# A change to a kernel

A Trainium2 kernel in raw Bass. Each change is traced through the code before it is run; then its result is given, and at the end why.

## The inputs

From the reference program:

~~~python
kernel_name = 'mk_gnn_resnorm_d2_gnn_r32_842d1d'
~~~

The reference program's inputs, by name, type and shape:

~~~text
x: float32 [3125, 16]
src: int32 [103125]
dst: int32 [103125]
edge_attr_8: float32 [103125, 8]
L0_gnn_W1: float32 [8, 64]
L0_gnn_b1: float32 [64]
L0_gnn_W2: float32 [64, 256]
L0_gnn_b2: float32 [256]
L0_gnn_root: float32 [16, 16]
L0_gnn_bias: float32 [16]
L0_gnn_ln_w: float32 [16]
L0_gnn_ln_b: float32 [16]
L1_gnn_eps1: float32 []
L1_gnn_w1a: float32 [16, 16]
L1_gnn_b1a: float32 [16]
L1_gnn_w1b: float32 [16, 16]
L1_gnn_b1b: float32 [16]
L1_gnn_eps2: float32 []
L1_gnn_w2a: float32 [16, 16]
L1_gnn_b2a: float32 [16]
L1_gnn_w2b: float32 [16, 16]
L1_gnn_b2b: float32 [16]
~~~

## The kernel

This version passes the check below. Parts that the changes do not touch are left out, as marked.

~~~python
import concourse.bass as bass
from concourse import mybir
from contextlib import ExitStack
NODES, F, EDGES = 3125, 16, 103125
EDGE_F, HIDDEN = 8, 64
P = 128
H = P // F
L = -(-NODES // H)
LP = L + L % 2
TILES = 8
UNIT = 2 * TILES
UNITS = -(-EDGES // (P * UNIT))
GROUPS = 2 * UNITS
WINDOW = P // 2
DMA_CONV, DMA_GIN = 12, 6
# ... lines 16 to 30 stand in the diff
    ctx = ExitStack()
    with ctx:
        def sb(name, shape, dt):
            return ctx.enter_context(nc.sbuf_tensor(name, shape, dt))
        def ps(name, shape, dt=f32):
            return ctx.enter_context(nc.psum_tensor(name, shape, dt))
        def sem(name):
            return ctx.enter_context(nc.semaphore(name))
# ... lines 39 to 41 left out
        def scope():
            stack = ctx.enter_context(ExitStack())
            return stack, lambda name, shape, dt: stack.enter_context(nc.sbuf_tensor(name, shape, dt))
        stack, early = scope()
        ids_all_sb = early("ids_all_sb", [P, GROUPS, 2 * TILES], i32)
        src_rows_sb = early("src_rows_sb", [GROUPS, P * TILES], i32)
        src_l_rows = early("src_l_rows", [GROUPS, P * TILES], f16)
# ... lines 49 to 61 stand in the diff
        picked = sb("picked", [P, ONEHOT, H, F], f32)
        w1_sb = sb("w1_sb", [2 * EDGE_F, P], f32)
        b1_sb = sb("b1_sb", [P, 1], f32)
# ... lines 65 to 74 left out
        iota_l = sb("iota_l", [P, LP], f16)
        slot_iota_sb = sb("slot_iota_sb", [P, WINDOW * UNIT], f16)
# ... lines 77 to 83 stand in the diff
        ea_sb = [sb(f"ea{s}", [2 * EDGE_F, 2, P * TILES // 2], f32) for s in range(2)]
        hid_sb = [sb(f"hid{s}", [P, 2, P * TILES // 2], f32) for s in range(2)]
        rows = [sb(f"rows{s}", [P, UNIT, 2 * F], f32) for s in range(2)]
# ... lines 87 to 90 left out
        dst_hf = sb("dst_hf", [P, TILES], f32)
        dst_lf = sb("dst_lf", [P, TILES], f32)
# ... lines 93 to 112 stand in the diff
        table_rest = sb("table_rest", [P, P], bf16)
        parts = [sb(f"parts{s}", [P, UNIT, SPLITS * F + 2], bf16) for s in range(2)]
        dst_hot = [sb(f"dst_hot{s}", [P, WINDOW, UNIT], bf16) for s in range(2)]
        sums = sb("sums", [P, UNITS, SPLITS * F + 1], f32)
# ... lines 117 to 127 left out
        y = sb("y", [P, 4 * H, F], f32)
        y2 = sb("y2", [P, 4 * H, F], f32)
# ... lines 130 to 136 stand in the diff
            return 7 * s if e.mlp else 2 + 3 * s
        consts_in = sem("consts_in")
        x_in = sem("x_in")
        ids_all_in = sem("ids_all_in")
        src_rows_in = sem("src_rows_in")
        consts_ready = sem("consts_ready")
        table_in = sem("table_in")
        v_done = sem("v_done")
        a_done = sem("a_done")
# ... lines 146 to 149 left out
        span_sum = sem("span_sum")
        form_known = sem("form_known")
        src_l_ready = sem("src_l_ready")
        l_rows_in = sem("l_rows_in")
        hot_steps = sem("hot_steps")
        slot_hots = sem("slot_hots")
        sums_done = [sem(f"sums_done{k}") for k in range(3)]
        class Local:
            def __init__(self, name, mlp, by_dma, summed):
# ... lines 159 to 162 left out
                self.rows_in = [sem(f"{name}_rows_in{s}") for s in range(2)]
                self.rows_used = sem(f"{name}_rows_used")
                self.turns = sem(f"{name}_turns")
                self.src_hots = [sem(f"{name}_src_hots{s}") for s in range(2)]
                self.gathered = [sem(f"{name}_gathered{s}") for s in range(2)]
                self.picks = [sem(f"{name}_picks{s}") for s in range(2)]
                self.chain = sem(f"{name}_chain")
# ... lines 170 to 177 left out
                self.stored = sem(f"{name}_stored")
                self.table = sem(f"{name}_table")
# ... lines 180 to 187 stand in the diff
                    self.silu = [sem(f"{name}_silu{s}") for s in range(2)]
                    self.we_made = [sem(f"{name}_we_made{b}") for b in range(2)]
# ... lines 190 to 207 left out
        def pairs(eng, step, first=0, last=GROUPS // 2):
            with eng.Fori(first, last) as i:
                for s in range(2):
                    step(2 * i + s, i, s)
# ... lines 212 to 235 left out
        @block.sync
        def _(sp):
# ... lines 238 to 243 stand in the diff
                sp.dma_start(x_row[0:n, c // P, :, :], x_rows[c:c + n, :].rearrange("l (h f) -> l h f", f=F)).then_inc(x_in, 16)
# ... lines 245 to 252 stand in the diff
            sp.wait_ge(src_l_ready, 1)
            sp.dma_start(l_rows.rearrange("u (g n) -> (u g) n", g=2), src_l_rows[:, :]).then_inc(l_rows_in, 16)
            learn_form(sp)
            def write_table(table, rows, done):
                sp.wait_ge(v_done, done)
                for c, n in CHUNKS:
                    sp.dma_start(table.rearrange("(l h) f -> l (h f)", h=H)[c:c + n, :],
                                 rows[0:n, c // P, :]).then_inc(table_in, 16)
            def feed(e, table=()):
                if table:
                    write_table(*table)
                def load(g, i, s, fresh=False):
                    if not fresh:
                        sp.wait_ge(e.rows_in[s], 16 * TILES * i)
                        sp.wait_ge(e.ids_used[s], i)
                    sp.dma_start(ids_sb[s][:, 0, :], ids[bass.ds(g, 1), :, :].rearrange("o p n -> p (o n)")).then_inc(e.ids_in[s], 16)
                    if e.mlp:
                        if not fresh:
                            sp.wait_ge(e.silu[s], i)
                        sp.dma_start(ea_sb[s][:, 0, :], edge_attr[bass.ds(g, 1), :, :].rearrange("o k n -> k (o n)")).then_inc(e.ea_in[s], 16)
                for g in range(2):
                    load(g, 0, g, fresh=True)
                pairs(sp, load, first=1)
            def feed_local(e, last=None, table=()):
                def load(u, i, s, fresh=False):
                    if not fresh:
                        sp.wait_ge(e.src_hots[s], i)
                    sp.dma_start(src_l_b[s][:, 0:e.onehot * P],
                                 l_rows[bass.ds(u, 1), e.by_dma * P:].to_broadcast([P, e.onehot * P])).then_inc(e.l_in[s], 16)
                    if not fresh:
                        sp.wait_ge(e.rows_in[s], 16 * e.by_dma * i)
                    sp.dma_start(ids_sb[s][:, :, :], ids[bass.ds(2 * u, 2), :, :].rearrange("g p n -> p g n")).then_inc(e.ids_in[s], 16)
                    if e.mlp:
                        if not fresh:
                            sp.wait_ge(e.silu[s], 2 * i)
                        sp.dma_start(ea_sb[s][:, :, :], edge_attr[bass.ds(2 * u, 2), :, :].rearrange("g k n -> k g n")).then_inc(e.ea_in[s], 16)
                if last:
                    sp.wait_ge(last.summed, 1)
                else:
                    sp.wait_ge(l_rows_in, 16)
                for s in range(2):
                    load(s, 0, s, fresh=True)
                if table:
                    write_table(*table)
                sp.wait_ge(e.table, 1)
                for k in range(SPLITS):
                    sp.dma_start(table_rest[REST * k:REST * k + REST, :], table_parts[0:REST, WHOLE, k, :]).then_inc(e.table_rest, 16)
                pairs(sp, load, first=1, last=UNITS // 2)
# ... lines 301 to 305 left out
            sp.wait_ge(v_done, V["out"])
# ... lines 307 to 309 left out
            for c, n in CHUNKS:
                m = min(n, full - c)
                sp.dma_start(o_flat[c * P:(c + m) * P].rearrange("(l k) -> l k", k=P), y_rows[0:m, c // P, :]).then_inc(out_done, 16)
            tail = (NODES - full * H) * F
            c, m = CHUNKS[-1][0], full - CHUNKS[-1][0]
            sp.dma_start(o_flat[full * P:NODES * F].rearrange("(o k) -> o k", o=1), y_rows[m:m + 1, c // P, 0:tail]).then_inc(out_done, 16)
            sp.wait_ge(out_done, 16 * (len(CHUNKS) + 1))
        @block.gpsimd
        def _(pool):
            learn_form(pool)
            def gather(e, table):
                def step(g, i, s):
# ... lines 322 to 324 left out
                    for t in range(TILES):
# ... lines 326 to 328 left out
                        ).then_inc(e.rows_in[s], 16)
                pairs(pool, step)
            def gather_local(e, table):
                def step(u, i, s, more):
                    pool.wait_ge(e.ids_in[s], 16 * (i + 1))
                    pool.wait_ge(e.rows_used, u + 1)
                    pool.sem_inc(e.turns, 1)
                    for t in range(e.by_dma):
# ... lines 337 to 339 left out
                        ).then_inc(e.rows_in[s], 16)
# ... lines 341 to 347 left out
        def _(pe):
            for e in (lconv, lgin1, lgin2):
# ... lines 350 to 357 stand in the diff
                    pe.sem_inc(conv.we_made[q][s], 1)
            def scatter(e, i, s):
                pe.wait_ge(e.hots[s], i + 1)
                pe.wait_ge(e.spreads[s], i + 1)
                for t in range(TILES):
                    for k in range(SPLITS):
                        mm = pe.matmul(acc[:, 0:L], spread[s][:, k, t, :, :].rearrange("p h f -> p (h f)"),
                                       hot_l[s][:, t, 0:L], start=False, stop=False, skip_group_check=True)
                    if e.mlp:
                        mm = pe.matmul(cnt[0:H, 0:L], hot_h[s][:, t, :], hot_l[s][:, t, 0:L],
# ... lines 368 to 380 stand in the diff
                    pe.matmul(we_ps[:, 2 * q + k, :], ones_sb[:, :], b2_rows[:, :, :].rearrange("p k n -> p (k n)"),
                              start=True, stop=False, skip_group_check=True)
                    mm = pe.matmul(we_ps[:, 2 * q + k, :], hid[:, P * (2 * q + k):P * (2 * q + k) + P], w2_sb[:, :],
                                   start=False, stop=True, skip_group_check=True)
                return mm
            def hidden(g, i, s):
                pe.wait_ge(conv.ea_in[s], 16 * (i + 1))
                pe.wait_ge(conv.hid_read, g + 1)
                pe.matmul(hid_ps, w1_sb[:, :], ea_sb[s][:, 0, :], start=True, stop=True).then_inc(conv.hid_made, 1)
            def edge_weights(g, i, s):
                pe.wait_ge(conv.silu[s], i + 1)
                for q in range(2):
# ... lines 393 to 399 stand in the diff
                pe.wait_ge(e.picks[s], i + 1)
                first = gather_bank(e, s)
                for t in range(e.onehot):
                    dst = bank[:, first + t // 4, P * (t % 4):P * (t % 4) + P]
                    for c in range(WHOLE):
                        for k in range(SPLITS):
                            pe.matmul(dst, src_hot[s][:, c, P * t:P * t + P], table_parts[:, c, k, :],
                                      start=(c == 0 and k == 0), stop=False, skip_group_check=True)
                    mm = pe.matmul(dst, src_hot[s][:, WHOLE, P * t:P * t + P], table_rest[:, :],
                                   start=False, stop=True, skip_group_check=True)
                mm.then_inc(e.gathered[s], 1)
            def sum_unit(e, u, i, s):
                pe.wait_ge(e.part3, u + 2)
                pe.wait_ge(e.dst_hots, u + 1)
                pe.wait_ge(e.stored, u + (2 if e.mlp else 1))
                n = SPLITS * F + (1 if e.mlp else 0)
                for g in range(2):
                    for t in range(TILES):
                        mm = pe.matmul(local_ps(e, s)[WINDOW * g:WINDOW * g + WINDOW, 0:n], dst_hot[s][:, :, TILES * g + t],
                                       parts[s][:, TILES * g + t, 0:n], start=(t == 0), stop=(t == TILES - 1))
                mm.then_inc(e.summed_unit[s], 1)
            def hidden_local(u, i, s, k):
                if k == 0:
                    pe.wait_ge(lconv.ea_in[s], 16 * (i + 1))
                    if not is_first(u):
                        pe.wait_ge(lconv.silu[1 - s], 2 * (i + s))
                else:
                    pe.wait_ge(lconv.silu[s], 2 * i + 1)
                pe.matmul(hid_ps, w1_sb[:, :], ea_sb[s][:, k, :], start=True, stop=True).then_inc(lconv.hid_made, 1)
            def edge_weights_local(u, i, s, quads):
                pe.wait_ge(lconv.silu[s], 2 * i + quads[0] // 2 + 1)
                for q in quads:
                    pe.wait_ge(lconv.we_read[q % 2], 2 * u + q // 2 + 1)
                    weights_of(hid_sb[s][:, q // 2, :], q % 2).then_inc(lconv.we_made[q % 2], 1)
            def local_pass(e):
                pe.wait_ge(e.table_rest, 16 * SPLITS)
                if e.mlp:
                    pe.wait_ge(consts_in, 16 * CONSTANTS)
                for s in range(2):
                    gather_onehot(e, s, 0, s)
                    if e.mlp:
                        for k in range(2):
                            hidden_local(s, 0, s, k)
                if e.mlp:
                    pe.wait_ge(consts_ready, 1)
                    edge_weights_local(0, 0, 0, (0, 1))
                def step(u, i, s, more):
                    if e.mlp:
                        edge_weights_local(u, i, s, (2, 3))
                        if more:
                            edge_weights_local(*next_of(u, i, s), (0, 1))
# ... lines 451 to 454 left out
                    if more == 2:
                        gather_onehot(e, *second_of(u, i, s))
                        if e.mlp:
                            hidden_local(*second_of(u, i, s), 1)
                all_units(pe, step)
# ... lines 460 to 475 stand in the diff
                scatter(conv, i - 1, s)
                edge_weights(g, i, s)
# ... lines 478 to 488 left out
            def cols(dst, weights, src, v):
                pe.wait_ge(v_done, v)
                pe.matmul(dst, weights, src, start=True, stop=True).then_inc(p_done, 1)
            def acols(dst, weights, src, a):
                pe.wait_ge(a_done, a)
                pe.matmul(dst, weights, src, start=True, stop=True).then_inc(p_done, 1)
            def to_rows(dst, src, v):
                pe.wait_ge(v_done, v)
                for c, n in CHUNKS:
                    mm = pe.transpose(dst[0:n, c:c + P], src[:, c:c + n], ident_sb[:, :])
# ... lines 499 to 518 left out
            for c, n in CHUNKS:
                mm = pe.matmul(hid_ps[0:n, c:c + P], tb[:, c:c + n], mat["w2b"], start=True, stop=True)
            mm.then_inc(p_done, 1)
        @block.scalar
        def _(act):
# ... lines 524 to 529 left out
            def silu_local(u, i, s, k):
                act.wait_ge(lconv.hid_made, 2 * u + k + 1)
                act.wait_ge(lconv.we_made[1], 2 * u + 1)
                act.activation(hid_sb[s][:, k, :], hid_ps, ACT.Silu, bias=b1_sb[:, 0:1]).then_inc(lconv.silu[s], 1)
# ... lines 534 to 537 left out
            def local_pass(e):
                def part(n, u, i, s):
                    if n == 0:
                        act.wait_ge(e.values, u + 1)
                        if not e.mlp:
                            act.wait_ge(e.rows_in[s], 16 * e.by_dma * (i + 1))
# ... lines 544 to 548 left out
                    act.activation(parts[s][:, :, n * F:n * F + F], value, ACT.Copy).then_inc((e.part1, e.part2, e.part3)[n], 1)
                def source_distance(u, i, s):
                    act.wait_ge(e.l_in[s], 16 * (i + 1))
                    act.wait_ge(hot_steps, 2 * u + 1)
                    for c in range(WHOLE + 1):
                        ins = act.activation(distance[:, c, :], src_l_b[s][:, 0:e.onehot * P], ACT.Abs, scale=-1.0,
                                             bias=columns_sb[:, c:c + 1])
                    ins.then_inc(hot_steps, 1)
                def source_hots(u, i, s):
                    act.wait_ge(e.gathered[s], i + 1)
                    act.wait_ge(hot_steps, 2 * u + 2)
                    act.activation(src_hot[s][:, :, 0:e.onehot * P], distance[:, :, :], ACT.Relu, scale=-1.0,
                                   bias=col_one).then_inc(e.src_hots[s], 1)
                    act.wait_ge(e.src_hots[s], i + 1)
                    act.sem_inc(hot_steps, 1)
# ... lines 564 to 574 stand in the diff
                    part(2, u, i, s)
                    if not is_first(u):
                        store(e, *last_of(u, i, s))
# ... lines 578 to 593 left out
                    if not is_first(u):
                        store(e, *last_of(u, i, s))
                if not e.mlp:
                    all_units(act, gin_step)
                else:
                    for s in range(2):
                        source_distance(s, 0, s)
                        source_hots(s, 0, s)
                    act.wait_ge(consts_in, 16 * CONSTANTS)
                    for s, k in ((0, 0), (0, 1), (1, 0)):
                        silu_local(s, 0, s, k)
                    act.wait_ge(consts_ready, 1)
                    all_units(act, conv_step)
                    for n in range(SPLITS):
                        part(n, UNITS - 1, UNITS // 2, 0)
                store(e, UNITS - 1, UNITS // 2, 0)
            def silu(g, i, s):
                act.wait_ge(conv.hid_made, g + 1)
                act.wait_ge(conv.we_made[1][s], i + 1)
                act.activation(hid_sb[s][:, 0, :], hid_ps, ACT.Silu, bias=b1_sb[:, 0:1]).then_inc(conv.silu[s], 1)
                act.wait_ge(conv.silu[s], i + 1)
                act.sem_inc(conv.hid_read, 1)
            def general_conv():
                act.wait_ge(consts_in, 16 * CONSTANTS)
                pairs(act, silu)
            in_form(act, lambda: local_pass(lconv), general_conv)
            def one(v, dst, src, fn, **kw):
                act.wait_ge(v_done, v)
                act.activation(dst, src, fn, **kw).then_inc(a_done, 1)
# ... lines 623 to 627 left out
            act.activation(tb[:, :], node_ps[:, 0:L], ACT.Relu, bias=vec["b1a"]).then_inc(a_done, 1)
            act.wait_ge(p_done, PD["gin1_b"])
            act.activation(h1_col[:, :], hid_ps[:, 0:L], ACT.Relu, bias=vec["b1b"]).then_inc(a_done, 1)
# ... lines 631 to 637 left out
        def _(dve):
# ... lines 639 to 646 left out
            for e in (lconv, lgin1, lgin2):
                dve.sem_inc(e.rows_used, 2)
                for s in range(2):
                    dve.sem_inc(e.picks[s], 1)
            for q in range(2):
                dve.sem_inc(lconv.we_read[q], 1)
            steps = {"n": 0}
            def chain(ins):
                steps["n"] += 1
                ins.then_inc(setup, 1)
            def chained():
                dve.wait_ge(setup, steps["n"])
# ... lines 659 to 665 left out
            for s in range(2):
                dve.memset(parts[s][:, :, SPLITS * F:], 1.0)
            chain(dve.memset(y[:, :, :], 0.0))
# ... lines 669 to 682 stand in the diff
            dve.wait_ge(span_sum, 1)
            dve.tensor_scalar(is_local[:, :], node_ps[0:1, 0:1], 0.0, None, ALU.is_equal).then_inc(form_known, 1)
            chained()
# ... lines 686 to 688 left out
            def prepare_b2():
# ... lines 690 to 699 left out
                for k in range(2):
                    chained()
                    ins = dve.scalar_tensor_tensor(b2_rows[0:SPLITS, :, :] if k else b2_left[:, 1, :, :], b2_part[:, k, :, :], keep[k],
# ... lines 703 to 706 left out
            def prepare_general():
                steps["n"] = known
                dve.wait_ge(consts_in, 16 * CONSTANTS)
                prepare_b2()
            def prepare_local():
# ... lines 712 to 722 stand in the diff
                                  iota_h.unsqueeze(1).unsqueeze(1).to_broadcast([P, UNITS, ONEHOT, H]), ALU.is_equal)
# ... lines 724 to 730 stand in the diff
                whole = source.rearrange("p c n -> p (c n)").rearrange("p (c n) -> p c n", n=P)
                left = picked[:, 0:4, :, :].rearrange("p c h f -> p c (h f)")
                at = {"n": 0}
# ... lines 734 to 742 left out
            def source_hots(e, u, i, s, chunks):
                n = e.onehot * P
                for c in chunks:
                    if c == 0:
                        dve.wait_ge(e.l_in[s], 16 * (i + 1))
                        dve.wait_ge(e.gathered[s], i + 1)
                    ins = dve.tensor_scalar(src_hot[s][:, c, 0:n], src_l_b[s][:, 0:n], columns_sb[:, c:c + 1], None, ALU.is_equal)
                    if c == WHOLE:
                        ins.then_inc(e.src_hots[s], 1)
# ... lines 752 to 755 left out
            def local_pass(e, source):
# ... lines 757 to 839 left out
                dve.wait_ge(e.stored, UNITS + 2)
                at = {"n": 0}
                def chain(ins):
                    at["n"] += 1
                    ins.then_inc(e.slots, 1)
                    dve.wait_ge(e.slots, at["n"])
                chain(dve.tensor_tensor(slot_v[:, :, :], sums[:, :, 0:F], sums[:, :, F:2 * F], ALU.add))
                chain(dve.tensor_tensor(slot_v[:, :, :], slot_v[:, :, :], sums[:, :, 2 * F:3 * F], ALU.add))
                chain(dve.tensor_copy(slot_parts[:, :, 0, :], slot_v[:, :, :]))
                chain(dve.tensor_tensor(slot_left[:, :, :], slot_v[:, :, :], slot_parts[:, :, 0, :], ALU.subtract))
# ... lines 850 to 865 stand in the diff
                left1, left2 = rest1[:, 0:TILES, :], rest2[:, 0:TILES, :]
                def step(g, i, s):
                    at = {"n": 0}
                    def chain(ins):
                        at["n"] += 1
                        ins.then_inc(e.vec, 1)
                    def chained(back=0):
                        dve.wait_ge(e.vec, per * g + at["n"] - back)
# ... lines 874 to 881 left out
                    dve.tensor_tensor(hot_h[s][:, :, :], dst_hf[:, :].unsqueeze(2).to_broadcast([P, TILES, H]),
                                      iota_h.unsqueeze(1).to_broadcast([P, TILES, H]), ALU.is_equal).then_inc(e.ids_used[s], 1)
# ... lines 884 to 886 left out
                    dve.wait_ge(e.rows_in[s], 16 * TILES * (i + 1))
# ... lines 888 to 912 left out
                    for k in range(SPLITS):
                        ins = dve.tensor_tensor(spread[s][:, k, :, :, :],
# ... lines 915 to 948 left out
            done(dve.scalar_tensor_tensor(ta[:, :], hid_ps[:, 0:L], vec["bias"], tb[:, :], ALU.add, ALU.add), "conv_out")
# ... lines 950 to 1006 left out
            done(dve.tensor_scalar(red[:, :], red[:, :], 1.0 / F, EPS, ALU.mult, ALU.add), "out_var")
            dve.wait_ge(a_done, A["sqrt"])
# ... lines 1009 to 1015 stand in the diff
A = {"conv_sqrt": 1, "conv_silu": 2, "res1_sqrt": 3, "gin1_mid": 4, "h1": 5, "gin2_mid": 6, "exp": 7, "ln": 8, "sqrt": 9}
PD = {"rep": 1, "root": 2, "x1_row": 7, "gin1_a": 8, "gin1_b": 9, "h1_row": 10, "gin2_a": 11, "logits": 12}
def kernel(**inputs):
# ... lines 1019 to 1025 left out
    x_rows = x_pad.reshape(L, P)
    slots = GROUPS * TILES * P
    src = np.zeros(slots, np.int32)
    dst = np.full(slots, NODES, np.int32)
    src[:EDGES], dst[:EDGES] = a["src"], a["dst"]
    ids = np.concatenate([v.reshape(GROUPS, TILES, P).transpose(0, 2, 1) for v in (src, dst)], axis=2)
# ... lines 1032 to 1037 stand in the diff
        columns[:, c] = c * P + p
    columns[:SPLITS * REST, WHOLE] = WHOLE * P + p[:SPLITS * REST] % REST
    columns[:, WHOLE + 1], columns[:, WHOLE + 2], columns[:, WHOLE + 3] = p % WINDOW, 1.0, 0.0
    attr = np.zeros((slots, EDGE_F), f32)
    attr[:EDGES] = a["edge_attr_8"]
    attr = attr.reshape(GROUPS, 2, 2, 2, P, EDGE_F).transpose(0, 3, 5, 1, 2, 4).reshape(GROUPS, 2 * EDGE_F, 4 * P)
# ... lines 1044 to 1048 left out
    w1 = diagonal(a["L0_gnn_W1"], 2)
    b1 = np.tile(a["L0_gnn_b1"], 2).reshape(P, 1)
    w2 = a["L0_gnn_W2"].reshape(HIDDEN, F, F).transpose(0, 2, 1).reshape(HIDDEN, F * F)
    w2 = diagonal(w2, 2)
    b2 = np.broadcast_to(a["L0_gnn_b2"].reshape(F, F).T.reshape(1, 1, F * F), (SPLITS, 2, F * F))
    mats = {"root": a["L0_gnn_root"], "w1a": a["L1_gnn_w1a"],
            "w1b": a["L1_gnn_w1b"], "w2a": a["L1_gnn_w2a"], "w2b": a["L1_gnn_w2b"],
            "mean": np.full((F, F), 1.0 / F, f32)}
    vecs = {"bias": a["L0_gnn_bias"], "ln_w": a["L0_gnn_ln_w"], "ln_b": a["L0_gnn_ln_b"], "b1a": a["L1_gnn_b1a"],
            "b1b": a["L1_gnn_b1b"], "b2a": a["L1_gnn_b2a"], "eps1": np.full(F, a["L1_gnn_eps1"]),
# ... lines 1059 to 1065 stand in the diff
        "ident": np.eye(P, dtype=f32),
        "iota_cols": np.broadcast_to(np.arange(LP).astype(np.float16), (P, LP)),
        "slot_iota": np.broadcast_to(np.repeat(np.arange(WINDOW), UNIT).astype(np.float16), (P, WINDOW * UNIT)),
# ... lines 1069 to 1078 left out
~~~

## The check

Each version is built for the chip and then run in the instruction-level simulator with its race detector on. The run must end, and the outputs must be finite and agree with the reference within bounds. A version can fail by a data race, a semaphore race, a deadlock, NaN or inf, wrong values, a read of memory that it has not written, or a refusal by the build. The simulator fills memory that was never written with NaN and refuses most reads of bytes that still belong to an earlier tile. The race detector takes semaphore waits and drains, with what follows from them, as order. Queue order serves between TensorE's matmuls and transposes, except in the row-tile case below; on another engine it does not order a compute instruction's write after an earlier compute instruction's read, whatever the distance. It also counts as data races, when nothing orders them, two engines on one PSUM bank and 32-partition quadrant, reads included; two matmuls from different row tiles of one tiling mode into one bank and quadrant; and two Pool instructions in which different Q7 cores both read or both write the same 16 partitions, the cores being counted from each operand's start partition. A wait on an engine's compute instruction covers its earlier compute instructions. Most reads of SBUF or PSUM bytes last written under another tensor's name are refused, padding included.

## Change 1, to the kernel above

~~~diff
--- before.py
+++ after.py
@@ -16,15 +16,21 @@
 ONEHOT = UNIT - DMA_GIN
 WHOLE = L // P
 REST = L - WHOLE * P
-BATCH = 3
+TURN = 3
+TURNS = UNITS // TURN
+TURN_L = L // TURNS
+REACH = 64
+MARGIN = (REACH - TURN_L) // 2
+BANK = 512
 CHUNKS = [(c, min(P, L - c)) for c in range(0, L, P)]
 SPLITS = 3
 VECS = ["bias", "ln_w", "ln_b", "b1a", "b1b", "b2a", "eps1", "eps2"]
 MATS = ["root", "w1a", "w1b", "w2a", "w2b", "mean"]
 EPS = 1e-5
-CONSTANTS = 13
-assert UNITS % 2 == 1 and UNITS % BATCH == 0 and SPLITS * REST <= P
-def gnn_kernel(nc, x_rows, x_cols, ids, ids_all, src_rows, bases, slot_bases, edge_attr, w1, b1, w2, b2, mats, vecs,
+CONSTANTS = 11
+assert UNITS % 2 == 1 and UNITS == TURN * TURNS and L == TURN_L * TURNS and SPLITS * REST <= P
+assert REACH == WINDOW and TURN_L * (TURNS - 1) + REACH <= BANK
+def gnn_kernel(nc, x_rows, x_cols, ids, ids_all, src_rows, bases, slot_bases, first_cols, edge_attr, w1, b1, w2, b2, mats, vecs,
                b2b_row, ident, iota_cols, slot_iota, columns, out):
     f32, bf16, f16, i32 = mybir.dt.float32, mybir.dt.bfloat16, mybir.dt.float16, mybir.dt.int32
     ALU, ACT, AX = mybir.AluOpType, mybir.ActivationFunctionType, mybir.AxisListType
@@ -49,13 +55,15 @@
         src_h_sb = early("src_h_sb", [P, GROUPS, TILES], i32)
         local_dst = early("local_dst", [P, GROUPS, TILES], f32)
         stack.close()
-        slot_l = sb("slot_l", [P, UNITS, LP], bf16)
+        slot_l = sb("slot_l", [P, UNITS, REACH], bf16)
+        slot_hf = sb("slot_hf", [P, UNITS, H, F], bf16)
+        hot_l = [sb(f"hot_l{s}", [P, TILES, LP], bf16) for s in range(2)]
         stack, early = scope()
         slot_v = early("slot_v", [P, UNITS, F], f32)
         slot_left = early("slot_left", [P, UNITS, F], f32)
         slot_parts = early("slot_parts", [P, UNITS, SPLITS, F], bf16)
-        slot_spread = [early(f"slot_spread{j}", [P, SPLITS, H, F], bf16) for j in range(BATCH)]
-        slot_cnt = [early(f"slot_cnt{j}", [P, H], f16) for j in range(BATCH)]
+        slot_spread = [early(f"slot_spread{b}", [P, TURN, SPLITS, H, F], bf16) for b in range(2)]
+        slot_cnt = early("slot_cnt", [P, UNITS, H], f16)
         stack.close()
         prod = [sb(f"prod{q}", [P, 4, F, F], f32) for q in range(2)]
         src_hot = [sb(f"src_hot{s}", [P, WHOLE + 1, ONEHOT * P], bf16) for s in range(2)]
@@ -77,7 +85,7 @@
         columns_sb = sb("columns_sb", [P, WHOLE + 4], f32)
         col_slot, col_one = columns_sb[:, WHOLE + 1:WHOLE + 2], columns_sb[:, WHOLE + 2:WHOLE + 3]
         iota_h = iota_l[:, 0:H]
-        zero_sb = sb("zero_sb", [P, L], bf16)
+        zero_sb = sb("zero_sb", [P, BANK], bf16)
         mat = {n: mats_sb[:, k, :] for k, n in enumerate(MATS)}
         vec = {n: vecs_sb[:, k:k + 1] for k, n in enumerate(VECS)}
         ids_sb = [sb(f"ids{s}", [P, 2, 2 * TILES], i32) for s in range(2)]
@@ -93,20 +101,21 @@
         hot_h = [sb(f"hot_h{s}", [P, TILES, H], bf16) for s in range(2)]
         msg = sb("msg", [P, TILES, F], f32)
         part = [sb(f"part{k}", [P, TILES, F], bf16) for k in range(SPLITS)]
-        hot_l = [slot_l[:, TILES * s:TILES * s + TILES, :] for s in range(2)]
         spread = [src_hot[s][:, :, :].rearrange("p a b -> p (a b)")[:, 0:SPLITS * TILES * P].rearrange(
             "p (k t h f) -> p k t h f", k=SPLITS, t=TILES, h=H) for s in range(2)]
         bases_sb = sb("bases_sb", [P, GROUPS], i32)
         slot_bases_sb = sb("slot_bases_sb", [P, UNITS], i32)
         local16 = sb("local16", [P, UNITS, UNIT], f16)
         masks = sb("masks", [P, UNITS, ONEHOT, H], bf16)
-        span = sb("span", [P, 4], f32)
+        span = sb("span", [P, 5], f32)
+        first_l = sb("first_l", [P, UNITS], f32)
         is_local = sb("is_local", [1, 1], i32)
         slot_n = sb("slot_n", [P, UNITS], i32)
         slot_ni = sb("slot_ni", [P, UNITS], i32)
+        slot_rel = sb("slot_rel", [P, UNITS], f32)
         slot_neg = sb("slot_neg", [P, UNITS], f32)
         slot_h = sb("slot_h", [P, UNITS, H], bf16)
-        slot_tmp = sb("slot_tmp", [P, LP], bf16)
+        slot_tmp = sb("slot_tmp", [P, REACH], bf16)
         distance = sb("distance", [P, WHOLE + 1, (UNIT - DMA_CONV) * P], f16)
         src_l_b = [sb(f"src_l_b{s}", [P, ONEHOT * P], f16) for s in range(2)]
         table_parts = sb("table_parts", [P, WHOLE + 1, SPLITS, P], bf16)
@@ -130,7 +139,8 @@
         red = sb("red", [P, 4 * H], f32)
         red2 = sb("red2", [P, 4 * H], f32)
         bank = ps("bank", [P, 8, 512])
-        acc, cnt, hid_ps, we_ps, node_ps = bank[:, 0, :], bank[:, 1, :], bank[:, 2, :], bank[:, 3:7, :], bank[:, 7, :]
+        hid_ps, we_ps, node_ps = bank[:, 2, :], bank[:, 3:7, :], bank[:, 7, :]
+        acc, cnt = bank[:, 0, MARGIN:MARGIN + L], bank[:, 1, MARGIN:MARGIN + L]
         def local_ps(e, s):
             return bank[:, 1, P * s:P * s + P] if e.mlp else bank[:, s, 0:P]
         def gather_bank(e, s):
@@ -180,8 +190,8 @@
                 self.table_steps = sem(f"{name}_table_steps")
                 self.table_rest = sem(f"{name}_table_rest")
                 self.slots = sem(f"{name}_slots")
-                self.spreads = [sem(f"{name}_slot_spreads{j}") for j in range(BATCH)]
-                self.spreads_used = [sem(f"{name}_slot_spreads_used{j}") for j in range(BATCH)]
+                self.spreads = [sem(f"{name}_slot_spreads{b}") for b in range(2)]
+                self.spreads_used = [sem(f"{name}_slot_spreads_used{b}") for b in range(2)]
                 if mlp:
                     self.ea_in = [sem(f"{name}_ea_in{s}") for s in range(2)]
                     self.hid_made = sem(f"{name}_hid_made")
@@ -238,6 +248,10 @@
             sp.dma_start(ids_all_sb[:, :, :], ids_all).then_inc(ids_all_in, 16)
             sp.dma_start(bases_sb[:, :], bases.to_broadcast([P, GROUPS])).then_inc(ids_all_in, 16)
             sp.dma_start(columns_sb[:, :], columns).then_inc(ids_all_in, 16)
+            for k in range(2):
+                sp.dma_start(slot_bases_sb[WINDOW * k:WINDOW * k + WINDOW, :],
+                             slot_bases[k:k + 1, :].to_broadcast([WINDOW, UNITS])).then_inc(ids_all_in, 16)
+            sp.dma_start(first_l[:, :], first_cols.to_broadcast([P, UNITS])).then_inc(ids_all_in, 16)
             sp.dma_start(src_rows_sb[:, :], src_rows).then_inc(src_rows_in, 16)
             sp.wait_ge(zeroed, 1)
             for c, n in CHUNKS:
@@ -245,8 +259,6 @@
             loads = [(iota_l[:, :], iota_cols), (w1_sb[:, :], w1), (b1_sb[:, :], b1), (slot_iota_sb[:, :], slot_iota),
                      (ident_sb[:, :], ident), (b2_sb[:, :, :], b2), (w2_sb[:, :], w2), (x_col[:, :], x_cols),
                      (mats_sb[:, :, :], mats), (vecs_sb[:, :], vecs), (b2b_sb[:, :], b2b_row)]
-            loads += [(slot_bases_sb[WINDOW * k:WINDOW * k + WINDOW, :], slot_bases[k:k + 1, :].to_broadcast([WINDOW, UNITS]))
-                      for k in range(2)]
             assert len(loads) == CONSTANTS
             for dst, src in loads:
                 sp.dma_start(dst, src).then_inc(consts_in, 16)
@@ -350,8 +362,7 @@
                 for s in range(2):
                     pe.sem_inc(e.gathered[s], 1)
                     pe.sem_inc(e.summed_unit[s], 1)
-                for j in range(BATCH):
-                    pe.sem_inc(e.spreads_used[j], 1)
+                    pe.sem_inc(e.spreads_used[s], 1)
             pe.sem_inc(lconv.we_made[1], 3)
             for q in range(2):
                 for s in range(2):
@@ -368,13 +379,13 @@
                                        start=False, stop=False, skip_group_check=True)
                 mm.then_inc(e.scattered[s], 1)
             def open_sums(e):
-                pe.matmul(acc[:, 0:L], zero_sb[:, 0:P], zero_sb[:, :], start=True, stop=False, skip_group_check=True)
+                pe.matmul(bank[:, 0, :], zero_sb[:, 0:P], zero_sb[:, :], start=True, stop=False, skip_group_check=True)
                 if e.mlp:
-                    pe.matmul(cnt[0:H, 0:L], zero_sb[:, 0:H], zero_sb[:, :], start=True, stop=False, skip_group_check=True)
+                    pe.matmul(bank[0:H, 1, :], zero_sb[:, 0:H], zero_sb[:, :], start=True, stop=False, skip_group_check=True)
             def close_sums(e):
-                mm = pe.matmul(acc[:, 0:L], zero_sb[:, 0:P], zero_sb[:, :], start=False, stop=True, skip_group_check=True)
+                mm = pe.matmul(bank[:, 0, :], zero_sb[:, 0:P], zero_sb[:, :], start=False, stop=True, skip_group_check=True)
                 if e.mlp:
-                    mm = pe.matmul(cnt[0:H, 0:L], zero_sb[:, 0:H], zero_sb[:, :], start=False, stop=True, skip_group_check=True)
+                    mm = pe.matmul(bank[0:H, 1, :], zero_sb[:, 0:H], zero_sb[:, :], start=False, stop=True, skip_group_check=True)
                 mm.then_inc(e.summed, 1)
             def weights_of(hid, q):
                 for k in range(2):
@@ -393,7 +404,7 @@
                     pe.wait_ge(conv.we_read[q], g + 1)
                     weights_of(hid_sb[s][:, 0, :], q).then_inc(conv.we_made[q][s], 1)
             pe.wait_ge(setup, SETUP_SPAN)
-            pe.matmul(node_ps[0:1, 0:1], span[:, 2:3], col_one, start=True, stop=True).then_inc(span_sum, 1)
+            pe.matmul(node_ps[0:1, 0:1], span[:, 4:5], col_one, start=True, stop=True).then_inc(span_sum, 1)
             learn_form(pe)
             def gather_onehot(e, u, i, s):
                 pe.wait_ge(e.src_hots[s], i + 1)
@@ -460,16 +471,21 @@
                 sum_unit(e, UNITS - 1, UNITS // 2, 0)
                 pe.wait_ge(e.stored, UNITS + 2)
                 open_sums(e)
-                with pe.Fori(0, UNITS // BATCH) as i:
-                    for j in range(BATCH):
-                        pe.wait_ge(e.spreads[j], i + 1)
-                        cols_l = slot_l[:, bass.ds(BATCH * i + j, 1), 0:L].rearrange("p o l -> p (o l)")
+                def scatter_turn(t, i, b):
+                    pe.wait_ge(e.spreads[b], i + 1)
+                    for j in range(TURN):
+                        unit = bass.ds(TURN * t + j, 1)
+                        reach = bass.ds(TURN_L * t, REACH)
+                        cols_l = slot_l[:, unit, :].rearrange("p o l -> p (o l)")
                         if e.mlp:
-                            pe.matmul(cnt[0:H, 0:L], slot_cnt[j][:, :], cols_l, start=False, stop=False, skip_group_check=True)
+                            pe.matmul(bank[0:H, 1, reach], slot_cnt[:, unit, :].rearrange("p o h -> p (o h)"), cols_l,
+                                      start=False, stop=False, skip_group_check=True)
                         for k in range(SPLITS):
-                            mm = pe.matmul(acc[:, 0:L], slot_spread[j][:, k, :, :].rearrange("p h f -> p (h f)"), cols_l,
+                            mm = pe.matmul(bank[:, 0, reach], slot_spread[b][:, j, k, :, :].rearrange("p h f -> p (h f)"), cols_l,
                                            start=False, stop=False, skip_group_check=True)
-                        mm.then_inc(e.spreads_used[j], 1)
+                    mm.then_inc(e.spreads_used[b], 1)
+                pairs(pe, scatter_turn, last=TURNS // 2)
+                scatter_turn(TURNS - 1, TURNS // 2, 0)
                 close_sums(e)
             def conv_step(g, i, s):
                 hidden(g, i, s)
@@ -564,11 +580,14 @@
                 def slot_distance(u):
                     if not is_first(u):
                         act.wait_ge(slot_hots, 2 * u)
-                    act.activation(slot_tmp[:, :], iota_l[:, :], ACT.Abs, bias=slot_neg[:, bass.ds(u, 1)]).then_inc(slot_hots, 1)
+                    act.activation(slot_tmp[:, :], iota_l[:, 0:REACH], ACT.Abs, bias=slot_neg[:, bass.ds(u, 1)]).then_inc(slot_hots, 1)
                 def slot_onehot(u):
                     act.wait_ge(slot_hots, 2 * u + 1)
                     act.activation(slot_l[:, bass.ds(u, 1), :].rearrange("p o l -> p (o l)"), slot_tmp[:, :], ACT.Relu,
                                    scale=-1.0, bias=col_one).then_inc(slot_hots, 1)
+                    act.activation(slot_hf[:, bass.ds(u, 1), :, :].rearrange("p o h f -> p (o h) f"),
+                                   slot_h[:, bass.ds(u, 1), :].rearrange("p o h -> p (o h)").unsqueeze(2).to_broadcast([P, H, F]),
+                                   ACT.Copy)
                 def gin_step(u, i, s, more):
                     part(0, u, i, s)
                     part(1, u, i, s)
@@ -669,14 +688,22 @@
             dve.wait_ge(ids_all_in, 16 * 3)
             chain(dve.tensor_tensor(local_dst[:, :, :], ids_all_sb[:, :, TILES:],
                                     bases_sb[:, :].unsqueeze(2).to_broadcast([P, GROUPS, TILES]), ALU.subtract))
+            dve.wait_ge(ids_all_in, 16 * 6)
+            chain(dve.tensor_scalar(slot_n[:, :], slot_bases_sb[:, :], col_slot, None, ALU.add))
             chained()
+            chain(dve.tensor_scalar(slot_ni[:, :], slot_n[:, :], 3, None, ALU.logical_shift_right))
             dve.tensor_reduce(span[:, 0:1], local_dst[:, :, :], AX.XY, ALU.max)
-            chain(dve.tensor_reduce(span[:, 1:2], local_dst[:, :, :], AX.XY, ALU.min))
+            dve.tensor_reduce(span[:, 2:3], local_dst[:, :, :], AX.XY, ALU.min)
             chained()
-            dve.tensor_scalar(span[:, 0:1], span[:, 0:1], float(WINDOW), None, ALU.is_ge)
-            chain(dve.tensor_scalar(span[:, 1:2], span[:, 1:2], 0.0, None, ALU.is_lt))
+            chain(dve.tensor_tensor(slot_rel[:, :], slot_ni[:, :], first_l[:, :], ALU.subtract))
             chained()
-            chain(dve.tensor_tensor(span[:, 2:3], span[:, 0:1], span[:, 1:2], ALU.add))
+            dve.tensor_reduce(span[:, 1:2], slot_rel[:, :], AX.X, ALU.max)
+            chain(dve.tensor_reduce(span[:, 3:4], slot_rel[:, :], AX.X, ALU.min))
+            chained()
+            dve.tensor_scalar(span[:, 0:2], span[:, 0:2], float(WINDOW), None, ALU.is_ge)
+            chain(dve.tensor_scalar(span[:, 2:4], span[:, 2:4], 0.0, None, ALU.is_lt))
+            chained()
+            chain(dve.tensor_reduce(span[:, 4:5], span[:, 0:4], AX.X, ALU.add))
             assert SETUP_SPAN == steps["n"]
             dve.wait_ge(src_rows_in, 16)
             chain(dve.tensor_scalar(src_rows_sb[:, :], src_rows_sb[:, :], 3, None, ALU.logical_shift_right))
@@ -712,11 +739,9 @@
                 steps["n"] = known
                 dve.wait_ge(consts_in, 16 * CONSTANTS)
                 chain(dve.tensor_scalar(src_h_sb[:, :, :], ids_all_sb[:, :, 0:TILES], H - 1, None, ALU.bitwise_and))
-                chain(dve.tensor_scalar(slot_n[:, :], slot_bases_sb[:, :], col_slot, None, ALU.add))
                 dve.tensor_copy(local16[:, :, :].rearrange("p u t -> p (u t)"), local_dst[:, :, :].rearrange("p g t -> p (g t)"))
+                chain(dve.tensor_scalar(slot_n[:, :], slot_n[:, :], H - 1, None, ALU.bitwise_and))
                 chained()
-                dve.tensor_scalar(slot_ni[:, :], slot_n[:, :], 3, None, ALU.logical_shift_right)
-                chain(dve.tensor_scalar(slot_n[:, :], slot_n[:, :], H - 1, None, ALU.bitwise_and))
                 dve.tensor_tensor(masks[:, :, :, :],
                                   src_h_sb[:, :, :].rearrange("p g t -> p (g t)").rearrange("p (u t) -> p u t", t=UNIT)[:, :, DMA_GIN:]
                                   .unsqueeze(3).to_broadcast([P, UNITS, ONEHOT, H]),
@@ -724,7 +749,7 @@
                 chained()
                 dve.tensor_tensor(slot_h[:, :, :], slot_n[:, :].unsqueeze(2).to_broadcast([P, UNITS, H]),
                                   iota_h.unsqueeze(1).to_broadcast([P, UNITS, H]), ALU.is_equal)
-                chain(dve.tensor_scalar(slot_neg[:, :], slot_ni[:, :], -1.0, None, ALU.mult))
+                chain(dve.tensor_scalar(slot_neg[:, :], slot_rel[:, :], -1.0, None, ALU.mult))
                 prepare_b2()
                 chained()
             def build_table(e, source):
@@ -850,16 +875,18 @@
                 chain(dve.tensor_copy(slot_parts[:, :, 1, :], slot_left[:, :, :]))
                 chain(dve.tensor_tensor(slot_left[:, :, :], slot_left[:, :, :], slot_parts[:, :, 1, :], ALU.subtract))
                 chain(dve.tensor_copy(slot_parts[:, :, 2, :], slot_left[:, :, :]))
-                with dve.Fori(0, UNITS // BATCH) as i:
-                    for j in range(BATCH):
-                        unit = bass.ds(BATCH * i + j, 1)
-                        dve.wait_ge(e.spreads_used[j], i + 1)
-                        if e.mlp:
-                            dve.tensor_scalar(slot_cnt[j][:, :], slot_h[:, unit, :].rearrange("p o h -> p (o h)"),
-                                              sums[:, unit, SPLITS * F:SPLITS * F + 1].rearrange("p o n -> p (o n)"), None, ALU.mult)
-                        dve.tensor_tensor(slot_spread[j][:, :, :, :],
-                                          slot_parts[:, unit, :, :].rearrange("p o k f -> p (o k) f").unsqueeze(2).to_broadcast([P, SPLITS, H, F]),
-                                          slot_h[:, unit, :].unsqueeze(3).to_broadcast([P, SPLITS, H, F]), ALU.mult).then_inc(e.spreads[j], 1)
+                if e.mlp:
+                    chain(dve.tensor_tensor(slot_cnt[:, :, :], slot_h[:, :, :],
+                                            sums[:, :, SPLITS * F:SPLITS * F + 1].to_broadcast([P, UNITS, H]), ALU.mult))
+                def spread_turn(t, i, b):
+                    dve.wait_ge(e.spreads_used[b], i + 1)
+                    units = bass.ds(TURN * t, TURN)
+                    dve.tensor_tensor(slot_spread[b][:, :, :, :, :],
+                                      slot_parts[:, units, :, :].unsqueeze(3).to_broadcast([P, TURN, SPLITS, H, F]),
+                                      slot_hf[:, units, :, :].unsqueeze(2).to_broadcast([P, TURN, SPLITS, H, F]),
+                                      ALU.mult).then_inc(e.spreads[b], 1)
+                pairs(dve, spread_turn, last=TURNS // 2)
+                spread_turn(TURNS - 1, TURNS // 2, 0)
                 dve.wait_ge(e.summed, 1)
             def edge_pass(e):
                 per = 9 if e.mlp else 7
@@ -1009,7 +1036,7 @@
             done(dve.reciprocal(red[:, :], red2[:, :]))
             after()
             done(dve.tensor_tensor(y[:, :, :], y[:, :, :], per_node(red), ALU.mult), "out")
-SETUP_SPAN = 5
+SETUP_SPAN = 8
 V = {"rep": 1, "rcnt": 3, "conv_out": 6, "conv_sq": 8, "conv_var": 9, "conv_pre": 13, "res1": 14,
      "res1_sq": 16, "res1_var": 17, "x1": 19, "x1_row": 23, "gin1_in": 26, "h1": 27, "h1_row": 31, "gin2_in": 34,
      "shifted": 40, "expsum": 41, "out_var": 49, "out": 51}
@@ -1032,6 +1059,7 @@
     ids_all = ids.transpose(1, 0, 2)
     bases = dst[::TILES * P].reshape(1, GROUPS)
     slot_bases = bases.reshape(UNITS, 2).T
+    first_cols = (TURN_L * (np.arange(UNITS) // TURN) - MARGIN).astype(f32).reshape(1, UNITS)
     p = np.arange(P)
     columns = np.full((P, WHOLE + 4), -1.0, f32)
     for c in range(WHOLE):
@@ -1059,7 +1087,8 @@
             "eps2": np.full(F, a["L1_gnn_eps2"])}
     arrays = {
         "x_rows": x_rows, "x_cols": x_rows.T, "ids": ids, "ids_all": ids_all,
-        "src_rows": src.reshape(GROUPS, TILES * P), "bases": bases, "slot_bases": slot_bases, "edge_attr": attr, "w1": w1, "b1": b1, "w2": w2, "b2": b2,
+        "src_rows": src.reshape(GROUPS, TILES * P), "bases": bases, "slot_bases": slot_bases, "first_cols": first_cols,
+        "edge_attr": attr, "w1": w1, "b1": b1, "w2": w2, "b2": b2,
         "mats": np.stack([diagonal(mats[n], H) for n in MATS], axis=1),
         "vecs": np.stack([np.tile(vecs[n], H) for n in VECS], axis=1),
         "b2b_row": np.broadcast_to(np.tile(a["L1_gnn_b2b"], H), (P, P)),
~~~

### Trace

1. Hunks in order.
 - Constants: TURN=3, TURNS=17, TURN_L=23, REACH=64, MARGIN=20, BANK=512. CONSTANTS goes 13 to 11, and a `first_cols` input is added.
 - Buffers: slot_l shrinks to [P,51,64]. slot_hf and a separate hot_l are new. slot_spread becomes two buffers of TURN units, slot_cnt covers all units, and zero_sb becomes [P,512]. span has 5 columns; first_l and slot_rel are new; slot_tmp is [P,64].
 - PSUM: acc and cnt become columns 20:411 of banks 0 and 1.
 - Semaphores: spreads and spreads_used are counted per parity b.
 - SP: the two slot_bases loads and a first_l load move onto `ids_all_in`.
 - PE: open/close cover 512 columns, the span matmul reads span[:,4:5], and scatter_turn replaces the Fori.
 - ACT: slot_tmp is computed over 64 columns, and an activation writes slot_hf.
 - DVE: span setup is extended, prepare_local loses slot_n/slot_ni work, and spread_turn replaces the batch loop. SETUP_SPAN is 8.
 - Host: first_cols is built.

2. Arithmetic of the constants. L=ceil(3125/8)=391=23*17, and UNITS=51=3*17. The last reach starts at 23*16=368 and ends at 432, within 512. `len(loads)` was 11+2 and is now 11, matching CONSTANTS. These asserts hold.

3. Do the columns land where acc is read? For turn t, first_l=23t-20 and rel=l-23t+20. The one-hot column goes to bank column 23t+rel=l+20, and acc starts at MARGIN=20. Suppose sorted destinations with about 33 edges per node. Unit 0 has base 0, so rel starts at 20. Unit 2's last slots are near node 218, l=27, rel 47. Unit 50 has group 101 with base 3125, so slots reach node 3188, l=398, rel 398-348=50. All lie in 0..63. Columns beyond 411 carry zero sums and are never read through acc. If a unit falls outside, span[:,1] or span[:,3] sends the kernel to the general form. The placement is right.

4. PSUM bits. `pe.matmul(bank[:, 0, :], ..., start=True` writes 512 fp32 columns, one whole bank, so later start=False matmuls at any dynamic reach add to zeros. In bank 1 the open covers rows 0:8, the same rows that the count matmul writes. The sweep therefore accumulates properly.

5. Double-buffered spreads. PE increments spreads_used[s] once at the start. DVE at t=0 waits 1. At t=2 (i=1,b=0) it waits 2, given by PE after t=0. At t=16 (i=8,b=0) it waits 9, the initial 1 plus turns 0,2,...,14. PE waits spreads[b]>=i+1 in step with that. `pairs(..., last=8)` covers turns 0..15 and the extra call covers 16. There is no cycle here.

6. Aliasing. The first early stack holds 6528+4096+2048+3264+3264=19200 bytes, now under slot_l (6528) and slot_hf (13056). Could ACT write slot_hf while src_l_rows is still being stored? ACT's source_distance waits l_in, which SP issues only after `l_rows_in`, so that store has landed. The last DVE reads of src_h_sb and local_dst stand in prepare_local; the ACT units run after `consts_ready`, whose increment is in left-out lines. The second early stack is 3264+3264+4896+4608+816=16848 bytes. It stays inside prod (8192) and src_hot0 (10240 more), and DVE ends the pass by waiting `e.summed`. That closes the reuse.

7. Who orders slot_hf for DVE? Its activation has no increment of its own. The later `store` on ACT raises e.stored, and DVE waits UNITS+2. A wait on an engine's later compute instruction covers its earlier compute instructions, so spread_turn reads written bytes. slot_cnt is chained on e.slots before the spreads that PE waits on.

8. Operand shapes. The spread multiply names four free dims. The output is contiguous. slot_parts collapses to (9,8,16), and slot_hf to (3,3,128) with a zero step in the middle. Each fits three dims when merged per operand; how the builder merges is not printed. All operands are bf16 in SBUF, legal on VectorE.

9. SETUP_SPAN count. Old: four chains printed in the diff (local_dst, min, is_lt, add) against 5, so one came before. New: local_dst 2, slot_n 3, slot_ni 4, slot_rel 5, min 6, is_lt 7, final add 8. This equals 8. The unchained reductions of local_dst are covered by the later slot_rel wait before span is read.

10. `ids_all_in`. SP issues ids_all, bases and columns, each with `.then_inc(ids_all_in, 16)`. Then, with no wait between, come two slot_bases DMAs and one first_l DMA, also `.then_inc(ids_all_in, 16)`. The total is 96. DVE keeps `dve.wait_ge(ids_all_in, 16 * 3)` and then reads ids_all_sb and bases_sb for local_dst; only afterwards does it `wait_ge(ids_all_in, 16 * 6)`. Before the change three DMAs gave exactly 48, so that wait meant all of them.

11. Is the threshold of 48 now met only by the first three? The Trainium skill, on DMA, says that completion is not FIFO per issuing engine, that each SDMA engine's increments arrive independently, and that two in-flight DMAs on one semaphore let a wait pass before the earlier one has landed. ids_all is the large load (128 rows of 6528 bytes), while the three added loads carry at most 204 bytes per row. For instance, eight SDMA engines that finish early can have added their increments for all six loads, which gives 48 with ids_all still moving on the others. Nothing on SP stops the later three being in flight, since the next wait there, `zeroed`, follows all six.

12. Does the second wait close it? It stands after the local_dst subtraction, so it protects slot_n, first_l and the later reads but not `ids_all_sb[:, :, TILES:]` or `bases_sb`. Elsewhere in the printed code multi-DMA semaphores such as consts_in and table_rest are waited at their full total, and ring semaphores gate the next issue. Only this wait stops at a partial sum.

13. Weighing. The layout, bit handling, spread ring and counts hold; the collapsed four-dim multiply remains a small build risk. The partial wait of 48 among 96 unordered increments exists on every schedule, at the start of setup, so it is met first. It also leaves the ids_all_sb read unordered with its DMA, but the direct fault is the semaphore itself. The forecast is a semaphore race.

Verdict before the run: it fails with a semaphore race (chance of passing: 6 in 100).

### Result

The version failed with a semaphore race.

~~~text
SemaphoreRace: DVE (I-5064) waits for semaphore $102 ids_all_in >= 48, which can be met by SP (I-52) (incremented it to 16), SP (I-53) (incremented it to 32), SP (I-54) (incremented it to 48) and also by SP (I-55) (incremented it to 64), SP (I-56) (incremented it to 80), SP (I-57) (incremented it to 96): on hardware the wait may pass after either.
~~~

## Trying a fix

Step 10 found this fault. I-5064 is the DVE wait `16 * 3`, that is 48. I-52 to I-54 are the three original loads. I-55 to I-57 are the moved slot_bases and first_l loads, which raise `ids_all_in` to 96 without waiting for it.

~~~diff
--- before.py
+++ after.py
@@ -686,8 +686,7 @@
                 dve.memset(parts[s][:, :, SPLITS * F:], 1.0)
             chain(dve.memset(y[:, :, :], 0.0))
-            dve.wait_ge(ids_all_in, 16 * 3)
+            dve.wait_ge(ids_all_in, 16 * 6)
             chain(dve.tensor_tensor(local_dst[:, :, :], ids_all_sb[:, :, TILES:],
                                     bases_sb[:, :].unsqueeze(2).to_broadcast([P, GROUPS, TILES]), ALU.subtract))
-            dve.wait_ge(ids_all_in, 16 * 6)
             chain(dve.tensor_scalar(slot_n[:, :], slot_bases_sb[:, :], col_slot, None, ALU.add))
             chained()
~~~

Six loads of 16 make 96, so the first DVE wait now needs every increment and none is left to race. SP issues all six before its wait on `zeroed`, so the larger count adds no cycle in the printed lines. No chained instruction moves, and SETUP_SPAN stays 8. The remaining risk is a second fault in the new sweep, such as slot_hf ordering or a left-out wait on `ids_all_in`, that this early race hid. Chance of passing: 79 in 100.

The patched version passed the check.

The pass confirms the cause and shows that no second fault stood behind this one in the check; the patched version was not run on a chip. The patch cures the fault: 96 is the full total of the six loads. It gives up an overlap, since the `local_dst` subtraction now also waits for the `slot_bases_sb` and `first_l` loads, which it does not read. A separate semaphore for those three, waited at 48, would keep the overlap.

## Why change 1 failed

The rule comes from the message and from the Trainium skill on DMA: completion is not FIFO per issuing engine, and DMAs in flight on one semaphore can fill a wait before the earlier one has landed.

Before the change, 48 was the full total, because the `slot_bases_sb` loads counted on `consts_in`, waited at `16 * CONSTANTS`.

A chip would be exposed too: `local_dst` could be computed from stale `ids_all_sb` or `bases_sb`, a kind of failure that the skill reports as observed on trn2. This kernel's failing version was not run on a chip.

The trace in hindsight. The forecast was right, and by the true cause. Steps 10 and 11 decided it, and step 12 correctly sees that the later wait stands after the `local_dst` read.

Step 7 rested on left-out lines, among them the body of `store` and the calls of `slot_onehot`; step 6 left the increment of `consts_ready` open. The patch touches neither, and the patched version passed, so the check accepts the order of `slot_hf` and the reuse of the early buffers as they stand. Step 8 left the merging of the four-dim multiply open; the build accepted it.

To carry over. When a change puts more DMAs on an existing semaphore, recount every wait on it: a wait for less than the sum of all increments no longer tells which loads have landed, unless each increment that it leaves out is ordered after the wait or after the increments that it counts.
